# Closing pair: last Winograd product and output tail split into column quarters and spread over the vector, scalar and Pool engines

A Trainium2 kernel in raw Bass, reviewed for correctness before it was run.

## The reference

~~~python
import numpy as np
import jax
import jax.numpy as jnp
def _softmax(x, axis=-1):
    return jax.nn.softmax(x, axis=axis)
def _gelu(x):
    return jax.nn.gelu(x, approximate=True)
def _silu(x):
    return jax.nn.silu(x)
def _sigmoid(x):
    return jax.nn.sigmoid(x)
def _layernorm(x, axis=-1, eps=1e-05):
    m = jnp.mean(x, axis=axis, keepdims=True)
    v = jnp.var(x, axis=axis, keepdims=True)
    return (x - m) / jnp.sqrt(v + eps)
def _scatter_add(tgt, idx, src, axis=0):
    return tgt.at[idx].add(src)
def _segment_sum(src, seg, n):
    return jax.ops.segment_sum(src, seg, n)
kernel_name = 'mk_adaln_ffn_d1_seqx_r4_145234'
def setup_inputs(seed: int=0):
    np.random.seed(seed)
    _w = jnp.asarray
    def _rec_inputs():
        import jax
        import jax.numpy as jnp
        _rk = jax.random.key(seed)
        x = -7.109e-05 + 0.9999 * jax.random.normal(jax.random.fold_in(_rk, 1), (128, 64, 1024), jnp.float32)
        _lenS = 64 - jax.random.randint(jax.random.fold_in(_rk, 7), (128,), 0, max(1, 64 // 4) + 1, jnp.int32)
        _lenS2 = 64 - jax.random.randint(jax.random.fold_in(_rk, 8), (128,), 0, max(1, 64 // 4) + 1, jnp.int32)
        itok_B_0_15 = jax.random.randint(jax.random.fold_in(_rk, 11), (128,), 0, 16, jnp.int32)
        return (x, itok_B_0_15)
    x, itok_B_0_15 = _rec_inputs()
    def _L0_cond_setup():
        import jax, jax.numpy as jnp
        import numpy as np
        NUM_CONDITIONS = 16
        IN_CH = 64
        OUT_CH = 64
        B = 64
        T = 1024
        key = jax.random.key(seed)
        k_x, k_w, k_c = jax.random.split(key, 3)
        x = jax.random.normal(k_x, (B, IN_CH, T), dtype=jnp.float32)
        bound = float(np.sqrt(6.0 / IN_CH))
        weights = jax.random.uniform(k_w, (NUM_CONDITIONS, IN_CH, OUT_CH), dtype=jnp.float32, minval=-bound, maxval=bound)
        condition = jax.random.randint(k_c, (B,), 0, NUM_CONDITIONS, dtype=jnp.int64)
        return {'x': x, 'weights': weights, 'condition': condition}
    _L0_cond_all = _L0_cond_setup()
    _L0_cond_in = {k: v for k, v in _L0_cond_all.items() if k in ('weights',)}
    del _L0_cond_all
    def _L0_ffn_setup():
        import jax, jax.numpy as jnp
        import numpy as np
        C_CLAMP = 0.5
        EPS = 1e-06
        key = jax.random.key(seed)
        ks = jax.random.split(key, 6)
        B_, S, D, O, R, E = (4, 512, 1024, 1024, 16, 8)
        x = jax.random.normal(ks[0], (B_, S, D), dtype=jnp.float32)
        W = jax.random.normal(ks[1], (O, D), dtype=jnp.float32) * (1.0 / np.sqrt(D))
        b = jax.random.normal(ks[2], (O,), dtype=jnp.float32) * 0.01
        A = jax.random.normal(ks[3], (E, D, R), dtype=jnp.float32) * (1.0 / np.sqrt(D))
        Bm = jax.random.normal(ks[4], (E, R, O), dtype=jnp.float32) * (1.0 / np.sqrt(R))
        p_scores = jax.random.uniform(ks[5], (E,), dtype=jnp.float32)
        return {'x': x, 'W': W, 'b': b, 'A': A, 'B': Bm, 'p_scores': p_scores}
    _L0_ffn_all = _L0_ffn_setup()
    _L0_ffn_in = {k: v for k, v in _L0_ffn_all.items() if k in ('W', 'b', 'A', 'B', 'p_scores')}
    del _L0_ffn_all
    return {'x': x, 'itok_B_0_15': itok_B_0_15, 'L0_cond_weights': _L0_cond_in['weights'], 'L0_ffn_W': _L0_ffn_in['W'], 'L0_ffn_b': _L0_ffn_in['b'], 'L0_ffn_A': _L0_ffn_in['A'], 'L0_ffn_B': _L0_ffn_in['B'], 'L0_ffn_p_scores': _L0_ffn_in['p_scores']}
def reference(x, itok_B_0_15, L0_cond_weights, L0_ffn_W, L0_ffn_b, L0_ffn_A, L0_ffn_B, L0_ffn_p_scores):
    import jax
    import jax.numpy as jnp
    def _L0_cond_ref(x, weights, condition):
        import jax, jax.numpy as jnp
        import numpy as np
        NUM_CONDITIONS = 16
        IN_CH = 64
        OUT_CH = 64
        B = 64
        T = 1024
        W = weights[condition]
        return jnp.einsum('bct,bcd->bdt', x, W)
    def _L0_ffn_ref(x, W, b, A, B, p_scores):
        import jax, jax.numpy as jnp
        import numpy as np
        C_CLAMP = 0.5
        EPS = 1e-06
        z = jnp.einsum('bsd,od->bso', x, W) + b
        u = jnp.einsum('bsd,edr->ebsr', x, A)
        m = jnp.einsum('ebsr,ero,e->bso', u, B, p_scores)
        norm_z = jnp.linalg.norm(z, axis=-1, keepdims=True)
        norm_m = jnp.linalg.norm(m, axis=-1, keepdims=True)
        gamma = jnp.minimum(C_CLAMP * norm_z / (norm_m + EPS), 1.0)
        return z + gamma * m
    x = x + _L0_ffn_ref(_L0_cond_ref(x, L0_cond_weights, itok_B_0_15), L0_ffn_W, L0_ffn_b, L0_ffn_A, L0_ffn_B, L0_ffn_p_scores)
    return x
_drawn_inputs = setup_inputs
def setup_inputs(seed=0):
    import zlib
    import numpy as np
    out = dict(_drawn_inputs(seed))
    spreads = {}
    factors = {'L0_ffn_b': 8.0}
    for name, (base, spread) in spreads.items():
        noise = np.random.default_rng([zlib.crc32(name.encode()), seed]).standard_normal(out[name].shape)
        drawn = base * np.exp(spread * noise) if base else spread * noise
        out[name] = jnp.asarray(drawn.astype(out[name].dtype))
    for name, factor in factors.items():
        out[name] = (out[name] * factor).astype(out[name].dtype)
    return out
~~~

## The kernel before

This version passed the check below.

Parts that the change does not touch are left out, as marked.

~~~python
import concourse.bass as bass
from concourse import mybir
from contextlib import ExitStack
def conditioned_clamped_low_rank_linear_kernel(
    nc: bass.Bass,
    x: bass.AP,
    condition: bass.AP,
    cond_w: bass.AP,
    w: bass.AP,
    b: bass.AP,
    a: bass.AP,
    bm: bass.AP,
    p_scores: bass.AP,
    out: bass.AP,
):
    fp32 = mybir.dt.float32
    fp32r = mybir.dt.float32r
    bf16 = mybir.dt.bfloat16
    i32 = mybir.dt.int32
    ALU = mybir.AluOpType
    ACT = mybir.ActivationFunctionType
    B, C, D = x.shape
    E = cond_w.shape[1]
    _, X, R = a.shape
    P = 128
    PER = P // C
    TILES = B // PER
    PAIRS = TILES // 2
    KC = D // P
    HC = KC // 2
    H = D // 2
    XR = X * R
    WARM = 8
    STEPS = PAIRS // 2
    CLAMP, EPS = 0.5, 1e-6
    W11, W21, W22, T1, T2, T3, T4 = range(7)
    W12 = T4
    W_ORDER = (W11, W12, W21, W22)
    T_ORDER = (T4, T2, T1, T3)
    S1, S2, S3, S4 = range(4)
    S_ORDER = (S2, S3, S1, S4)
# ... lines 42 to 47 left out
    with ctx:
        def sb(name, shape, dt):
            return ctx.enter_context(nc.sbuf_tensor(name, shape, dt))
        def pb(name, shape):
            return ctx.enter_context(nc.psum_tensor(name, shape, fp32))
        def sem(name):
            return ctx.enter_context(nc.semaphore(name))
        with ExitStack() as loaded:
            w_hi_raw, w_lo_raw = (loaded.enter_context(nc.sbuf_tensor(name, [P, 7, HC, H], fp32))
                                  for name in ("w_hi_raw", "w_lo_raw"))
            a_lo_raw = loaded.enter_context(nc.sbuf_tensor("a_lo_raw", [P, KC, XR], fp32))
            b_lo_raw = loaded.enter_context(nc.sbuf_tensor("b_lo_raw", [P, D], fp32))
            u_raw = loaded.enter_context(nc.sbuf_tensor("u_raw", [P, 2 * P], fp32))
# ... lines 61 to 64 left out
        u_lo = sb("u_lo", [P, 2 * P], fp32r)
        a_hi = sb("a_hi", [P, KC, XR], fp32r)
        b_hi = sb("b_hi", [P, D], fp32r)
        bias = sb("bias", [P, 3, H], fp32)
        mixer = sb("mixer", [P, 2, P], fp32)
        x_in = sb("x_in", [P, 4, D], fp32)
        y = sb("y", [P, KC, 2, 2 * P], fp32r)
        s_hi = sb("s_hi", [P, 4, HC, P], fp32r)
        s_lo = sb("s_lo", [P, 4, HC, P], fp32r)
        s14 = sb("s14", [P, 2, HC, P], fp32)
        s23 = sb("s23", [P, 2, HC, P], fp32)
        u_hi = sb("u_hi", [P, 2 * P], fp32r)
        z0 = sb("z0", [P, 2, D], fp32)
        z1 = sb("z1", [P, D], fp32)
        squares = sb("squares", [P, D], bf16)
        cond_ids = sb("cond_ids", [1, B], i32)
        stats = sb("stats", [P, 24], fp32)
        half = stats[:, 0:1]
        p_col = stats[:, 1:2]
        table_out = stats[:, 2:3]
        z11_sq, z12_sq = stats[:, 3:4], stats[:, 4:5]
        def stat(n, r):
            return stats[:, 6 + 2 * n + r:7 + 2 * n + r]
        Z_SQ, M_SQ, NORM_Z, NORM_M, TWICE_M, HALF_OVER_M, GAMMA = range(7)
        y_hi, y_lo = y[:, :, 0, :], y[:, :, 1, :]
        lo, up_ = slice(0, H), slice(H, D)
        idle = squares[:, lo]
        raw11 = w_hi_raw[:, T1, :, :]
        raw12 = w_lo_raw[:, T1, :, :]
        raw21 = w_hi_raw[:, T3, :, :]
        raw22 = w_lo_raw[:, T2, :, :]
        raw = {W11: raw11, W12: raw12, W21: raw21, W22: raw22}
        raw_t = {T1: raw12, T2: raw22, T3: w_lo_raw[:, T3, :, :], T4: raw21}
        a_raw = a_lo_raw[:, :, :]
        b_raw = b_lo_raw[:, :]
        mix_ps = pb("mix_ps", [P, 2, H])
        a_ps = pb("a_ps", [P, H])
        b_ps = pb("b_ps", [P, H])
        c_ps = pb("c_ps", [P, H])
        m_ps = pb("m_ps", [P, D])
        u_ps = pb("u_ps", [P, H])
        m_last_ps = mix_ps[:, :, :].rearrange("p h n -> p (h n)")
        x_loaded = [sem(f"x_loaded{s}") for s in range(4)]
        mixer_loaded = [sem(f"mixer_loaded{r}") for r in range(2)]
        out0_stored = sem("out0_stored")
        out1_stored = sem("out1_stored")
        w_loaded = {n: [sem(f"w{name}_{k}_loaded") for k in range(HC)]
                    for n, name in ((W11, "11"), (W12, "12"), (W21, "21"), (W22, "22"))}
# ... lines 113 to 154 left out
        z22_ready = sem("z22_ready")
        z11_squared = sem("z11_squared")
        z12_squared = sem("z12_squared")
        z1_squared = sem("z1_squared")
        m_squared = [sem(f"m{r}_squared") for r in range(2)]
        z0_sum_ready = sem("z0_sum_ready")
        norm_z_ready = [sem(f"norm_z{r}_ready") for r in range(2)]
        norm_m_ready = [sem(f"norm_m{r}_ready") for r in range(2)]
        residual0_ready = sem("residual0_ready")
        residual1_ready = sem("residual1_ready")
        u_done = sem("u_done")
        u_copied = sem("u_copied")
        u_summed = sem("u_summed")
        u_hi_ready = sem("u_hi_ready")
        u_lo_ready = sem("u_lo_ready")
        m_done = [sem(f"m{r}_done") for r in range(2)]
        twice_m_ready = [sem(f"twice_m{r}_ready") for r in range(2)]
        over_m_ready = [sem(f"over_m{r}_ready") for r in range(2)]
        gamma_ready = [sem(f"gamma{r}_ready") for r in range(2)]
        out0_ready = sem("out0_ready")
        out1_ready = sem("out1_ready")
        def steps(engine, step):
            step(0, True, False)
            with engine.Fori(1, STEPS - 1) as i:
                step(i, False, False)
            step(STEPS - 1, False, True)
        def halves(t, h):
            return 2 * t + h + 1
        def s_count(p, n):
            return 4 * (p - 1) + S_ORDER.index(n) + 1
        def w_count(n, k):
            return HC * W_ORDER.index(n) + k + 1
        def t_count(n, g):
            return 2 * T_ORDER.index(n) + g + 1
        def chunks(operand, g):
            return operand[:, 2 * g:2 * g + 2, :]
        def y_part(tile, r, h):
            return tile[:, h * HC:(h + 1) * HC, r * P:(r + 1) * P]
        def mixed(h):
            return mix_ps[:, h, :].rearrange("p (k n) -> p k n", k=HC)
        def mixed_1(h):
            return m_ps[:, h * H:(h + 1) * H].rearrange("p (k n) -> p k n", k=HC)
        def first_condition(engine, t, q):
# ... lines 198 to 207 left out
        def _(sp):
# ... lines 209 to 217 left out
            sp.dma_start(cond_ids[:, :], condition.rearrange("(o n) -> o n", o=1)).then_inc(ids_loaded, 16)
            sp.dma_start(x_in[:, 0, :], x_tiles[0]).then_inc(x_loaded[0], 16)
            sp.wait_ge(mixer_zeroed, 1)
            sp.wait_ge(ids_loaded, 16)
            sp.dma_start(first_mixer(0, 0), cond_block(first_condition(sp, 0, 0))).then_inc(mixer_loaded[0], 16)
            sp.dma_start(x_in[:, 1, :], x_tiles[1]).then_inc(x_loaded[1], 16)
            sp.dma_start(first_mixer(1, 0), cond_block(first_condition(sp, 1, 0))).then_inc(mixer_loaded[1], 16)
            load_w(W11, (2, 3))
# ... lines 226 to 234 left out
            for r in range(2):
                sp.dma_start(x_in[:, 2 + r, :], x_tiles[2 + r]).then_inc(x_loaded[2 + r], 16)
            sp.wait_ge(ids_loaded, 16)
            for r in range(2):
                sp.wait_ge(mix_done, halves(r, 1))
                load_mixer(2 + r, r)
            def step(i, first, last):
                for j in range(2):
# ... lines 243 to 246 left out
                    if first:
                        sp.wait_ge(residual0_ready, 2)
                        sp.dma_start(x_in[:, 0, :], x_tiles[4]).then_inc(x_loaded[0], 16)
                        sp.wait_ge(mix_done, halves(2, 1))
                        load_mixer(4, 0)
# ... lines 252 to 259 left out
                    if not first and not closing:
                        sp.wait_ge(residual0_ready, 2 * p)
                        sp.dma_start(x_in[:, 2 * (1 - j), :], x_tiles[2 * p + 2]
                                     ).then_inc(x_loaded[2 * (1 - j)], 16)
                        load_mixer(2 * p + 2, 0)
                    sp.wait_ge(out0_ready, p)
                    sp.dma_start(out_tiles[2 * p - 2], z0[:, 1 - j, :]).then_inc(out0_stored, 16)
            steps(sp, step)
            for h, c in enumerate((lo, up_)):
                sp.wait_ge(out1_ready, PAIRS + h)
                sp.dma_start(out_tiles[TILES - 1][:, c], z1[:, c]).then_inc(out1_stored, 16)
            sp.wait_ge(out0_ready, PAIRS)
            sp.dma_start(out_tiles[TILES - 2][:, lo], z0[:, 1, lo]).then_inc(out0_stored, 16)
            sp.wait_ge(out0_stored, 16 * (PAIRS + 1))
            sp.wait_ge(out1_stored, 16 * (PAIRS + 1))
        @block.gpsimd
        def _(pool):
            def make_s1(p):
                pool.wait_ge(s2_made, p)
                nc.gpsimd.tensor_tensor(s14[:, 0, :, :], s23[:, 0, :, :], s14[:, 0, :, :], ALU.add).then_inc(s1_made, 1)
            def make_s4(p):
                pool.wait_ge(s2_made, p)
                nc.gpsimd.tensor_tensor(s14[:, 1, :, :], s14[:, 1, :, :], s23[:, 0, :, :],
                                        ALU.subtract).then_inc(s4_made, 1)
            def residual1(p, slot):
                pool.wait_ge(z1_squared, p + 1)
                nc.gpsimd.tensor_tensor(z1[:, :], z1[:, :], x_in[:, slot, :], ALU.add).then_inc(residual1_ready, 1)
            def residual0(p, par, h):
                cols = slice(h * H, (h + 1) * H)
                pool.wait_ge(z12_squared if h else z11_squared, p + 1)
                nc.gpsimd.tensor_tensor(z0[:, par, cols], z0[:, par, cols], x_in[:, 2 * par, cols],
                                        ALU.add).then_inc(residual0_ready, 1)
            def norm_z0(p):
                pool.wait_ge(z11_squared, p + 1)
                pool.wait_ge(z12_squared, p + 1)
                nc.gpsimd.tensor_tensor(stat(Z_SQ, 0), z11_sq, z12_sq, ALU.add).then_inc(z0_sum_ready, 1)
                pool.wait_ge(z0_sum_ready, p + 1)
                nc.gpsimd.tensor_tensor(stat(NORM_Z, 0), stat(Z_SQ, 0), half, ALU.pow).then_inc(norm_z_ready[0], 1)
            def norm_z1(p):
                pool.wait_ge(z1_squared, p + 1)
                nc.gpsimd.tensor_tensor(stat(NORM_Z, 1), stat(Z_SQ, 1), half, ALU.pow).then_inc(norm_z_ready[1], 1)
            def norm_m(p, r):
                pool.wait_ge(m_squared[r], p + 1)
                nc.gpsimd.tensor_tensor(stat(NORM_M, r), stat(M_SQ, r), half, ALU.pow).then_inc(norm_m_ready[r], 1)
            nc.gpsimd.memset(squares[:, :], 0.0).then_inc(idle_set, 1)
            nc.gpsimd.memset(half, 0.5).then_inc(half_set, 1)
            pool.wait_ge(half_set, 1)
            def step(i, first, last):
                for j in range(2):
                    p = 2 * i + j
                    opening = first and j == 0
                    if first and j == 1:
                        norm_z1(0)
                        norm_m(0, 1)
                        norm_z0(0)
                    elif not opening:
                        norm_z1(p - 1)
                        residual1(p - 1, 2 * (1 - j) + 1)
                        norm_m(p - 1, 1)
                        make_s1(p)
                        norm_z0(p - 1)
                        residual0(p - 1, 1 - j, 1)
                        make_s4(p)
                    if not opening:
                        residual0(p, j, 0)
                        norm_m(p - 1, 0)
            steps(pool, step)
            norm_m(PAIRS - 1, 1)
            norm_z1(PAIRS - 1)
            norm_m(PAIRS - 1, 0)
            norm_z0(PAIRS - 1)
        @block.scalar
        def _(act):
            def split_w(n, chunks_of_w=range(HC)):
                for k in chunks_of_w:
                    act.wait_ge(w_loaded[n][k], 16)
                    nc.scalar.copy(w_hi[:, n, k, :], raw[n][:, k, :]).then_inc(w_hi_ready, 1)
            def split_t(n, g):
                act.wait_ge({T1: t1_made, T2: t2_made, T3: t3_made, T4: t4_made}[n], g + 1)
                if n == T4:
                    act.wait_ge(plain_done, 4)
                elif n == T1:
                    act.wait_ge(w_lo_ready, w_count(W11, HC - 1))
                elif n == T3:
                    act.wait_ge(t_lo_ready, t_count(T4, g))
                nc.scalar.copy(chunks(w_hi[:, n, :, :], g), chunks(raw_t[n], g)).then_inc(t_hi_ready, 1)
            def split_y(t, r, h, source=mixed):
                act.wait_ge(mix_done, halves(t, h))
                nc.scalar.copy(y_part(y_hi, r, h), source(h)).then_inc(y_hi_ready, 1)
            def copy_y(p, h, first):
                if not first:
                    act.wait_ge(s_lo_ready, s_count(p - 1, S4 if h else S1))
                nc.scalar.copy(s14[:, h, :, :], mixed(h)).then_inc(y_copied, 1)
            def split_s(p, n, first=False):
                act.wait_ge({S1: s1_made, S2: s2_made, S3: s3_made, S4: s4_made}[n], p)
                if not first:
                    act.wait_ge(p_done[{S1: 5, S2: 6, S3: 7, S4: 3}[n]], p - 1)
                nc.scalar.copy(s_hi[:, n, :, :], s_raw(n)).then_inc(s_hi_ready, 1)
            def copy_u(p, first):
                act.wait_ge(u_done, p + 1)
# ... lines 360 to 365 left out
            def square_z11(p, par, opening):
                act.wait_ge(z11_ready, p + 1)
                if not opening:
                    act.wait_ge(z12_squared, p)
                    act.wait_ge(m_squared[1], p)
                    act.wait_ge(z0_sum_ready, p)
                nc.scalar.activation(squares[:, lo], z0[:, par, lo], ACT.Square,
                                     accum_out=z11_sq).then_inc(z11_squared, 1)
            def square_z12(p, par, before):
                act.wait_ge(z12_ready, p + 1)
                act.wait_ge(before, p + 1)
                nc.scalar.activation(squares[:, lo], z0[:, par, up_], ACT.Square,
                                     accum_out=z12_sq).then_inc(z12_squared, 1)
            def square_z1(p, opening):
                act.wait_ge(z21_ready, p + 1)
                act.wait_ge(z22_ready, p + 1)
                if opening:
                    act.wait_ge(z12_squared, 1)
                else:
                    act.wait_ge(m_squared[0], p)
                    act.wait_ge(norm_z_ready[1], p)
                nc.scalar.activation(squares[:, :], z1[:, :], ACT.Square,
                                     accum_out=stat(Z_SQ, 1)).then_inc(z1_squared, 1)
            def square_m1(p, opening):
                act.wait_ge(m_done[1], p + 1)
# ... lines 391 to 393 left out
                nc.scalar.activation(squares[:, :], m_ps[:, :], ACT.Square,
                                     accum_out=stat(M_SQ, 1)).then_inc(m_squared[1], 1)
            def square_m0(p, first):
                act.wait_ge(m_done[0], p + 1)
                act.wait_ge(z11_squared, p + 2)
                if not first:
                    act.wait_ge(norm_m_ready[0], p)
                nc.scalar.activation(squares[:, :], m_ps[:, :], ACT.Square,
                                     accum_out=stat(M_SQ, 0)).then_inc(m_squared[0], 1)
            act.dma_start(raw11[:, 0, :], w_blocks[W11][0]).then_inc(w_loaded[W11][0], 16)
            act.wait_ge(half_set, 1)
            nc.scalar.activation(table_out, half, ACT.Square).then_inc(table_loaded, 1)
            act.wait_ge(mixer_zeroed, 1)
            act.wait_ge(ids_loaded, 16)
# ... lines 408 to 470 left out
                            split_y(2 * p + 3, 1, h)
                    if not closing:
                        square_z1(p, False)
                        square_m1(p, False)
            steps(act, step)
            act.wait_ge(m_done[1], PAIRS)
            act.wait_ge(m_squared[0], PAIRS - 1)
            act.wait_ge(norm_m_ready[1], PAIRS - 1)
            nc.scalar.activation(squares[:, :], m_ps[:, :], ACT.Square,
                                 accum_out=stat(M_SQ, 1)).then_inc(m_squared[1], 1)
            act.wait_ge(z21_ready, PAIRS)
            act.wait_ge(z22_ready, PAIRS)
            act.wait_ge(m_squared[1], PAIRS)
            act.wait_ge(norm_z_ready[1], PAIRS - 1)
            nc.scalar.activation(squares[:, :], z1[:, :], ACT.Square,
                                 accum_out=stat(Z_SQ, 1)).then_inc(z1_squared, 1)
            act.wait_ge(m_done[0], PAIRS)
            act.wait_ge(z1_squared, PAIRS)
            act.wait_ge(norm_m_ready[0], PAIRS - 1)
            nc.scalar.activation(squares[:, :], m_last_ps, ACT.Square,
                                 accum_out=stat(M_SQ, 0)).then_inc(m_squared[0], 1)
            square_z12(PAIRS - 1, 1, m_squared[0])
            act.wait_ge(out0_ready, PAIRS + 1)
            act.dma_start(out_tiles[TILES - 2][:, up_], z0[:, 1, up_]).then_inc(out0_stored, 16)
        @block.vector
        def _(dve):
            def split_w(n, chunks_of_w=range(HC)):
                for k in chunks_of_w:
                    dve.wait_ge(w_hi_ready, w_count(n, k))
                    nc.vector.tensor_tensor(w_lo[:, n, k, :], raw[n][:, k, :], w_hi[:, n, k, :].bitcast(fp32),
                                            ALU.subtract).then_inc(w_lo_ready, 1)
            def make_t3(g):
                nc.vector.tensor_tensor(chunks(raw_t[T3], g), chunks(raw22, g), chunks(raw12, g), ALU.subtract
                                        ).then_inc(t3_made, 1)
            def make_t1(g):
                dve.wait_ge(t3_made, g + 1)
                dve.wait_ge(w_lo_ready, w_count(W12, 2 * g + 1))
                nc.vector.tensor_tensor(chunks(raw_t[T1], g), chunks(raw12, g), chunks(raw11, g), ALU.subtract
                                        ).then_inc(t1_made, 1)
            def make_t2(g):
                dve.wait_ge(t1_made, g + 1)
                dve.wait_ge(w_lo_ready, w_count(W22, 2 * g + 1))
                nc.vector.tensor_tensor(chunks(raw_t[T2], g), chunks(raw22, g), chunks(raw_t[T1], g), ALU.subtract
                                        ).then_inc(t2_made, 1)
# ... lines 515 to 519 left out
            def split_t(n, g):
# ... lines 521 to 525 left out
                nc.vector.tensor_tensor(chunks(w_lo[:, n, :, :], g), chunks(raw_t[n], g),
                                        chunks(w_hi[:, n, :, :], g).bitcast(fp32), ALU.subtract
                                        ).then_inc(t_lo_ready, 1)
            def split_y(p, r, h, opening=False, source=mixed):
                dve.wait_ge(y_hi_ready, halves(2 * p + r, h))
                if r == 0 and not opening:
# ... lines 532 to 549 left out
            def sum_u(p):
                dve.wait_ge(u_copied, p + 1)
                nc.vector.tensor_tensor(u_raw[:, :], u_ps[:, 0:2 * P], u_raw[:, :], ALU.add).then_inc(u_summed, 1)
            def split_u(p):
                dve.wait_ge(u_hi_ready, p + 1)
                nc.vector.tensor_tensor(u_lo[:, :], u_raw[:, :], u_hi[:, :].bitcast(fp32),
                                        ALU.subtract).then_inc(u_lo_ready, 1)
            def make_gamma(p, r):
# ... lines 558 to 560 left out
                dve.wait_ge(twice_m_ready[r], p + 1)
                nc.vector.reciprocal(stat(HALF_OVER_M, r), stat(TWICE_M, r)).then_inc(over_m_ready[r], 1)
                dve.wait_ge(norm_z_ready[r], p + 1)
                dve.wait_ge(over_m_ready[r], p + 1)
                nc.vector.tensor_scalar(stat(GAMMA, r), stat(NORM_Z, r), stat(HALF_OVER_M, r), 1.0, ALU.mult,
                                        ALU.min).then_inc(gamma_ready[r], 1)
            def add_m0(p, par):
                dve.wait_ge(gamma_ready[0], p + 1)
                dve.wait_ge(residual0_ready, 2 * p + 2)
                nc.vector.scalar_tensor_tensor(out=z0[:, par, :], in0=m_ps[:, :], scalar=stat(GAMMA, 0), in1=z0[:, par, :],
                                               op0=ALU.mult, op1=ALU.add).then_inc(out0_ready, 1)
            def add_m1(p):
                dve.wait_ge(gamma_ready[1], p + 1)
                dve.wait_ge(residual1_ready, p + 1)
                nc.vector.scalar_tensor_tensor(out=z1[:, :], in0=m_ps[:, :], scalar=stat(GAMMA, 1), in1=z1[:, :],
                                               op0=ALU.mult, op1=ALU.add).then_inc(out1_ready, 1)
            def make_u2(p, par):
                dve.wait_ge(p_done[6], p)
                dve.wait_ge(p1_biased, p)
                nc.vector.tensor_tensor(z0[:, par, up_], b_ps[:, :], z0[:, par, up_], ALU.add).then_inc(u2_ready, 1)
            def make_u3(p, par):
                dve.wait_ge(p_done[7], p)
                dve.wait_ge(u2_ready, p)
                nc.vector.tensor_tensor(z1[:, up_], b_ps[:, :], z0[:, par, up_], ALU.add).then_inc(u3_ready, 1)
            def make_z11(p, par):
                dve.wait_ge(p_done[2], p)
                nc.vector.tensor_tensor(z0[:, par, lo], b_ps[:, :], bias[:, 0, :], ALU.add).then_inc(z11_ready, 1)
            def make_z12(p, par):
                dve.wait_ge(p_done[3], p)
                nc.vector.tensor_tensor(z0[:, par, up_], c_ps[:, :], z0[:, par, up_], ALU.add).then_inc(z12_ready, 1)
            def make_z22(p):
                dve.wait_ge(p_done[5], p)
                nc.vector.tensor_tensor(z1[:, up_], c_ps[:, :], z1[:, up_], ALU.add).then_inc(z22_ready, 1)
            def add_p4_bias(p):
                dve.wait_ge(p_done[4], p)
                dve.wait_ge(out1_stored, 16 * p)
                nc.vector.tensor_tensor(z1[:, lo], a_ps[:, :], bias[:, 2, :], ALU.add).then_inc(p4_biased, 1)
# ... lines 598 to 623 left out
            dve.wait_ge(plain_done, 6)
            nc.vector.tensor_tensor(z1[:, lo], a_ps[:, :], bias[:, 0, :], ALU.add).then_inc(z21_ready, 1)
            make_t2(0)
            sum_u(0)
            make_t2(1)
            split_u(0)
            dve.wait_ge(plain_done, 7)
            nc.vector.tensor_tensor(z0[:, 0, up_], c_ps[:, :], bias[:, 1, :], ALU.add).then_inc(z12_ready, 1)
            make_t4(0)
            for h in range(2):
                split_y(1, 0, h)
            make_t4(1)
            dve.wait_ge(plain_done, 8)
            nc.vector.tensor_tensor(z1[:, up_], m_ps[:, lo], bias[:, 1, :], ALU.add).then_inc(z22_ready, 1)
            dve.wait_ge(z11_squared, 1)
            dve.wait_ge(z12_squared, 1)
            nc.vector.tensor_tensor(z0[:, 0, :], z0[:, 0, :], x_in[:, 0, :], ALU.add).then_inc(residual0_ready, 2)
            split_t(T4, 0)
            split_t(T4, 1)
# ... lines 643 to 648 left out
            dve.wait_ge(z1_squared, 1)
            nc.vector.tensor_tensor(z1[:, :], z1[:, :], x_in[:, 1, :], ALU.add).then_inc(residual1_ready, 1)
            make_gamma(0, 1)
            add_m1(0)
            split_t(T2, 1)
            split_s(1, S2)
            dve.wait_ge(s2_made, 1)
            nc.vector.tensor_tensor(s14[:, 0, :, :], s23[:, 0, :, :], s14[:, 0, :, :], ALU.add).then_inc(s1_made, 1)
            split_t(T1, 0)
            make_z11(1, 1)
# ... lines 659 to 669 left out
            def step(i, first, last):
                for j in range(2):
# ... lines 672 to 697 left out
                    dve.wait_ge(u3_ready, p)
                    nc.vector.tensor_tensor(z1[:, lo], z1[:, lo], z1[:, up_], ALU.add).then_inc(z21_ready, 1)
                    dve.wait_ge(z21_ready, p + 1)
                    make_z22(p)
                    if not closing:
                        split_y(p + 1, 1, 0)
                        make_s3(p + 1, False)
                        split_y(p + 1, 1, 1)
                        make_s2(p + 1, False)
            steps(dve, step)
            dve.wait_ge(z21_ready, PAIRS)
            dve.wait_ge(z22_ready, PAIRS)
            nc.vector.tensor_tensor(x_in[:, 3, :], z1[:, :], x_in[:, 3, :], ALU.add).then_inc(residual1_ready, 1)
            make_gamma(PAIRS - 1, 1)
            def close_1(c):
                nc.vector.scalar_tensor_tensor(out=z1[:, c], in0=m_ps[:, c], scalar=stat(GAMMA, 1), in1=x_in[:, 3, c],
                                               op0=ALU.mult, op1=ALU.add).then_inc(out1_ready, 1)
            dve.wait_ge(z1_squared, PAIRS)
            dve.wait_ge(gamma_ready[1], PAIRS)
            dve.wait_ge(residual1_ready, PAIRS)
            close_1(lo)
            make_z12(PAIRS - 1, 1)
            close_1(up_)
            dve.wait_ge(z12_ready, PAIRS)
            nc.vector.tensor_tensor(x_in[:, 2, up_], z0[:, 1, up_], x_in[:, 2, up_], ALU.add).then_inc(residual0_ready, 1)
            make_gamma(PAIRS - 1, 0)
            dve.wait_ge(gamma_ready[0], PAIRS)
            dve.wait_ge(residual0_ready, 2 * PAIRS)
            for c, x_sum in ((lo, z0[:, 1, lo]), (up_, x_in[:, 2, up_])):
                nc.vector.scalar_tensor_tensor(out=z0[:, 1, c], in0=m_last_ps[:, c], scalar=stat(GAMMA, 0), in1=x_sum,
                                               op0=ALU.mult, op1=ALU.add).then_inc(out0_ready, 1)
        @block.tensor
        def _(pe):
            def mix(r, slot, h, source=mixed):
                for k in range(HC):
                    made = nc.tensor.matmul(source(h)[:, k, :],
                                            x_in[:, slot, (h * HC + k) * P:(h * HC + k + 1) * P],
                                            mixer[:, r, :], start=True, stop=True)
                made.then_inc(mix_done, 1)
            def product(bank, hi, lo_, n, start=True, stop=True, w_arrives=False, group_open=False):
                for k in range(HC):
                    if w_arrives:
                        pe.wait_ge(w_hi_ready, w_count(n, k))
                        pe.wait_ge(w_lo_ready, w_count(n, k))
                    passes = [(hi, w_hi), (hi, w_lo), (lo_, w_hi)]
                    for i, (left, right) in enumerate(passes):
                        summed = nc.tensor.matmul(bank, left[:, k, :], right[:, n, k, :],
                                                  start=(start and k == 0 and i == 0),
                                                  stop=(stop and k == HC - 1 and i == 2),
                                                  skip_group_check=stop and not start and not group_open)
                return summed
            def product_y(bank, r, h, n, start=True):
                return product(bank[:, :], y_part(y_hi, r, h), y_part(y_lo, r, h), n, start)
            def product_s(bank, s, n, start=True):
                return product(bank[:, :], s_hi[:, s, :, :], s_lo[:, s, :, :], n, start)
            def plain(bank, r, h, n):
                product(bank, y_part(y_hi, r, h), y_part(y_lo, r, h), n, h == 0, h == 1, r == 0, True
                        ).then_inc(plain_done, 1)
            def y_ready(t, h):
                pe.wait_ge(y_hi_ready, halves(t, h))
                pe.wait_ge(y_lo_ready, halves(t, h))
            def s_ready(p, n):
                pe.wait_ge(s_hi_ready, s_count(p, n))
                pe.wait_ge(s_lo_ready, s_count(p, n))
            def u_ready(p):
                pe.wait_ge(u_hi_ready, p + 1)
                pe.wait_ge(u_lo_ready, p + 1)
            def down(p):
                def both(k):
                    return nc.tensor.matmul(u_ps[:, :], a_hi[:, k, :], y[:, k, :, :], start=(k == 0), stop=(k == KC - 1))
                both(0)
                for k in range(KC):
                    nc.tensor.matmul(u_ps[:, 0:2 * P], a_lo[:, k, :], y[:, k, 0, :], start=False, stop=False)
                for k in range(1, HC):
                    both(k)
                pe.wait_ge(y_lo_ready, halves(2 * p + 1, 1))
                for k in range(HC, KC):
                    summed = both(k)
                summed.then_inc(u_done, 1)
            def up(r, m):
                part = slice(r * P, (r + 1) * P)
                passes = [(u_hi, b_hi), (u_hi, b_lo), (u_lo, b_hi)]
                for n, (left, right) in enumerate(passes):
                    for h in range(2):
                        c = slice(h * H, (h + 1) * H)
                        summed = nc.tensor.matmul(m[:, c], left[:, part], right[:, c], start=(n == 0), stop=(n == 2))
                summed.then_inc(m_done[r], 1)
            def mix_next_0(i, j, p):
                pe.wait_ge(x_loaded[2 * (1 - j)], 16 * (i + j + 1))
# ... lines 787 to 833 left out
            def step(i, first, last):
                for j in range(2):
# ... lines 836 to 842 left out
                    else:
                        pe.wait_ge(u3_ready, p - 1)
                    product_y(b_ps, 0, 0, W11).then_inc(p_done[1], 1)
                    pe.wait_ge(y_hi_ready, halves(2 * p + 1, 1))
                    pe.wait_ge(y_lo_ready, halves(2 * p + 1, 0))
                    down(p)
                    pe.wait_ge(p1_biased, p)
                    product_y(b_ps, 0, 1, W21, False).then_inc(p_done[2], 1)
                    pe.wait_ge(out1_ready, p)
                    up(0, m_ps)
# ... lines 853 to 856 left out
                    else:
                        pe.wait_ge(p4_biased, p - 1)
                    product_y(a_ps, 1, 1, T4).then_inc(p_done[4], 1)
                    s_ready(p, S2)
                    if first:
                        pe.wait_ge(t_hi_ready, t_count(T2, 1))
                        pe.wait_ge(t_lo_ready, t_count(T2, 1))
                    pe.wait_ge(z11_ready, p + 1)
                    product_s(b_ps, S2, T2).then_inc(p_done[6], 1)
                    if not closing:
                        mix_next_0(i, j, p)
                    s_ready(p, S1)
                    if first:
                        pe.wait_ge(t_hi_ready, t_count(T1, 1))
                        pe.wait_ge(t_lo_ready, t_count(T1, 1))
                    pe.wait_ge(z12_ready, p)
                    product_s(c_ps, S1, T1).then_inc(p_done[5], 1)
                    s_ready(p, S3)
                    if first:
                        pe.wait_ge(t_hi_ready, t_count(T3, 1))
                        pe.wait_ge(t_lo_ready, t_count(T3, 1))
                    pe.wait_ge(u2_ready, p)
                    product_s(b_ps, S3, T3).then_inc(p_done[7], 1)
                    if not closing:
                        mix_next_1(i, j, p)
                    u_ready(p)
                    pe.wait_ge(out0_ready, p)
                    up(1, m_ps)
                    if closing:
                        up(0, m_last_ps)
                    s_ready(p, S4)
                    pe.wait_ge(z22_ready, p + 1)
                    product_s(c_ps, S4, W22, False).then_inc(p_done[3], 1)
            steps(pe, step)
_INS = ['x', 'itok_B_0_15', 'L0_cond_weights', 'L0_ffn_W', 'L0_ffn_b', 'L0_ffn_A', 'L0_ffn_B', 'L0_ffn_p_scores']
def kernel(**inputs):
    import numpy as _np
    import concourse.bacc as _bacc
    from concourse import mybir as _mybir
    from concourse.bass_utils import run_bass_kernel_spmd as _run
    nc = _bacc.Bacc("TRN2", target_bir_lowering=False, num_devices=1)
    arrays, args = {}, []
    laid_out = dict(inputs)
    laid_out['L0_ffn_W'] = _np.transpose(inputs['L0_ffn_W'])
    laid_out['L0_ffn_A'] = _np.transpose(inputs['L0_ffn_A'], (1, 0, 2))
    laid_out['L0_cond_weights'] = _np.transpose(inputs['L0_cond_weights'], (1, 0, 2))
    for name in _INS:
        a = _np.ascontiguousarray(laid_out[name])
        arrays[f"in_{name}_dram"] = a
        args.append(nc.dram_tensor(f"in_{name}_dram", a.shape, _mybir.dt.from_np(a.dtype), kind="ExternalInput").ap())
    shape = inputs['x'].shape
    args.append(nc.dram_tensor("out_0_dram", shape, _mybir.dt.float32, kind="ExternalOutput").ap())
    conditioned_clamped_low_rank_linear_kernel(nc, *args)
    r = _run(nc, [arrays], core_ids=[0])
    return r.results[0]["out_0_dram"]
~~~

## The change

The change shortens the tail after the last pair. The final S4 product into `c_ps` is issued as two 256-column halves, so that the bias sum and squares of the third quarter can start while the tensor engine is still on the fourth. The sum of the `z11` and `z12` squares moves to the vector engine. The fourth quarter of the last output is scaled by gamma on the scalar engine and added to its residual on Pool, while the vector engine finishes the lower half and the third quarter.

~~~diff
--- before.py
+++ after.py
@@ -82,13 +82,16 @@
         half = stats[:, 0:1]
         p_col = stats[:, 1:2]
         table_out = stats[:, 2:3]
         z11_sq, z12_sq = stats[:, 3:4], stats[:, 4:5]
+        z12_last_sq, z0_part = stats[:, 5:6], stats[:, 20:21]
         def stat(n, r):
             return stats[:, 6 + 2 * n + r:7 + 2 * n + r]
         Z_SQ, M_SQ, NORM_Z, NORM_M, TWICE_M, HALF_OVER_M, GAMMA = range(7)
         y_hi, y_lo = y[:, :, 0, :], y[:, :, 1, :]
         lo, up_ = slice(0, H), slice(H, D)
+        Q = H // 2
+        third, fourth = slice(H, H + Q), slice(H + Q, D)
         idle = squares[:, lo]
         raw11 = w_hi_raw[:, T1, :, :]
         raw12 = w_lo_raw[:, T1, :, :]
         raw21 = w_hi_raw[:, T3, :, :]
@@ -172,8 +175,10 @@
         over_m_ready = [sem(f"over_m{r}_ready") for r in range(2)]
         gamma_ready = [sem(f"gamma{r}_ready") for r in range(2)]
         out0_ready = sem("out0_ready")
         out1_ready = sem("out1_ready")
+        z0_part_ready = sem("z0_part_ready")
+        scaled_ready = sem("scaled_ready")
         def steps(engine, step):
             step(0, True, False)
             with engine.Fori(1, STEPS - 1) as i:
                 step(i, False, False)
@@ -326,9 +331,13 @@
             steps(pool, step)
             norm_m(PAIRS - 1, 1)
             norm_z1(PAIRS - 1)
             norm_m(PAIRS - 1, 0)
-            norm_z0(PAIRS - 1)
+            pool.wait_ge(z0_sum_ready, PAIRS)
+            nc.gpsimd.tensor_tensor(stat(NORM_Z, 0), stat(Z_SQ, 0), half, ALU.pow).then_inc(norm_z_ready[0], 1)
+            pool.wait_ge(scaled_ready, 1)
+            pool.wait_ge(residual0_ready, 2 * PAIRS + 1)
+            nc.gpsimd.tensor_tensor(z0[:, 1, fourth], z0[:, 1, fourth], x_in[:, 2, fourth], ALU.add).then_inc(out0_ready, 1)
         @block.scalar
         def _(act):
             def split_w(n, chunks_of_w=range(HC)):
                 for k in chunks_of_w:
@@ -488,10 +497,19 @@
             act.wait_ge(z1_squared, PAIRS)
             act.wait_ge(norm_m_ready[0], PAIRS - 1)
             nc.scalar.activation(squares[:, :], m_last_ps, ACT.Square,
                                  accum_out=stat(M_SQ, 0)).then_inc(m_squared[0], 1)
-            square_z12(PAIRS - 1, 1, m_squared[0])
-            act.wait_ge(out0_ready, PAIRS + 1)
+            act.wait_ge(m_squared[0], PAIRS)
+            act.wait_ge(z0_sum_ready, PAIRS - 1)
+            act.wait_ge(z12_ready, PAIRS)
+            nc.scalar.activation(squares[:, 0:Q], z0[:, 1, third], ACT.Square, accum_out=z12_sq).then_inc(z12_squared, 1)
+            act.wait_ge(z12_ready, PAIRS + 1)
+            nc.scalar.activation(squares[:, Q:H], z0[:, 1, fourth], ACT.Square,
+                                 accum_out=z12_last_sq).then_inc(z12_squared, 1)
+            act.wait_ge(gamma_ready[0], PAIRS)
+            nc.scalar.activation(z0[:, 1, fourth], m_last_ps[:, fourth], ACT.Copy, scale=stat(GAMMA, 0)
+                                 ).then_inc(scaled_ready, 1)
+            act.wait_ge(out0_ready, PAIRS + 2)
             act.dma_start(out_tiles[TILES - 2][:, up_], z0[:, 1, up_]).then_inc(out0_stored, 16)
         @block.vector
         def _(dve):
             def split_w(n, chunks_of_w=range(HC)):
@@ -715,16 +733,25 @@
             dve.wait_ge(z1_squared, PAIRS)
             dve.wait_ge(gamma_ready[1], PAIRS)
             dve.wait_ge(residual1_ready, PAIRS)
             close_1(lo)
-            make_z12(PAIRS - 1, 1)
+            for n, (c, p3_c) in enumerate(((third, slice(0, Q)), (fourth, slice(Q, H)))):
+                dve.wait_ge(p_done[3], PAIRS - 1 + n)
+                nc.vector.tensor_tensor(z0[:, 1, c], c_ps[:, p3_c], z0[:, 1, c], ALU.add).then_inc(z12_ready, 1)
+            dve.wait_ge(z11_squared, PAIRS)
+            dve.wait_ge(z12_squared, PAIRS)
+            nc.vector.tensor_tensor(z0_part, z11_sq, z12_sq, ALU.add).then_inc(z0_part_ready, 1)
+            for n, c in enumerate((third, fourth)):
+                dve.wait_ge(z12_ready, PAIRS + n)
+                nc.vector.tensor_tensor(x_in[:, 2, c], z0[:, 1, c], x_in[:, 2, c], ALU.add).then_inc(residual0_ready, 1)
+            dve.wait_ge(z0_part_ready, 1)
+            dve.wait_ge(z12_squared, PAIRS + 1)
+            nc.vector.tensor_tensor(stat(Z_SQ, 0), z0_part, z12_last_sq, ALU.add).then_inc(z0_sum_ready, 1)
             close_1(up_)
-            dve.wait_ge(z12_ready, PAIRS)
-            nc.vector.tensor_tensor(x_in[:, 2, up_], z0[:, 1, up_], x_in[:, 2, up_], ALU.add).then_inc(residual0_ready, 1)
             make_gamma(PAIRS - 1, 0)
             dve.wait_ge(gamma_ready[0], PAIRS)
-            dve.wait_ge(residual0_ready, 2 * PAIRS)
-            for c, x_sum in ((lo, z0[:, 1, lo]), (up_, x_in[:, 2, up_])):
+            dve.wait_ge(residual0_ready, 2 * PAIRS + 1)
+            for c, x_sum in ((lo, z0[:, 1, lo]), (third, x_in[:, 2, third])):
                 nc.vector.scalar_tensor_tensor(out=z0[:, 1, c], in0=m_last_ps[:, c], scalar=stat(GAMMA, 0), in1=x_sum,
                                                op0=ALU.mult, op1=ALU.add).then_inc(out0_ready, 1)
         @block.tensor
         def _(pe):
@@ -733,24 +760,24 @@
                     made = nc.tensor.matmul(source(h)[:, k, :],
                                             x_in[:, slot, (h * HC + k) * P:(h * HC + k + 1) * P],
                                             mixer[:, r, :], start=True, stop=True)
                 made.then_inc(mix_done, 1)
-            def product(bank, hi, lo_, n, start=True, stop=True, w_arrives=False, group_open=False):
+            def product(bank, hi, lo_, n, start=True, stop=True, w_arrives=False, group_open=False, c=slice(0, H)):
                 for k in range(HC):
                     if w_arrives:
                         pe.wait_ge(w_hi_ready, w_count(n, k))
                         pe.wait_ge(w_lo_ready, w_count(n, k))
                     passes = [(hi, w_hi), (hi, w_lo), (lo_, w_hi)]
                     for i, (left, right) in enumerate(passes):
-                        summed = nc.tensor.matmul(bank, left[:, k, :], right[:, n, k, :],
+                        summed = nc.tensor.matmul(bank, left[:, k, :], right[:, n, k, c],
                                                   start=(start and k == 0 and i == 0),
                                                   stop=(stop and k == HC - 1 and i == 2),
                                                   skip_group_check=stop and not start and not group_open)
                 return summed
             def product_y(bank, r, h, n, start=True):
                 return product(bank[:, :], y_part(y_hi, r, h), y_part(y_lo, r, h), n, start)
-            def product_s(bank, s, n, start=True):
-                return product(bank[:, :], s_hi[:, s, :, :], s_lo[:, s, :, :], n, start)
+            def product_s(bank, s, n, start=True, c=slice(0, H)):
+                return product(bank[:, c], s_hi[:, s, :, :], s_lo[:, s, :, :], n, start, c=c)
             def plain(bank, r, h, n):
                 product(bank, y_part(y_hi, r, h), y_part(y_lo, r, h), n, h == 0, h == 1, r == 0, True
                         ).then_inc(plain_done, 1)
             def y_ready(t, h):
@@ -885,9 +912,13 @@
                     if closing:
                         up(0, m_last_ps)
                     s_ready(p, S4)
                     pe.wait_ge(z22_ready, p + 1)
-                    product_s(c_ps, S4, W22, False).then_inc(p_done[3], 1)
+                    if closing:
+                        for c in (slice(0, Q), slice(Q, H)):
+                            product_s(c_ps, S4, W22, False, c).then_inc(p_done[3], 1)
+                    else:
+                        product_s(c_ps, S4, W22, False).then_inc(p_done[3], 1)
             steps(pe, step)
 _INS = ['x', 'itok_B_0_15', 'L0_cond_weights', 'L0_ffn_W', 'L0_ffn_b', 'L0_ffn_A', 'L0_ffn_B', 'L0_ffn_p_scores']
 def kernel(**inputs):
     import numpy as _np
~~~

## The check

The check is the build for the chip, then a run in the instruction-level simulator with its race detector on. The run must end, and the outputs must be finite and agree with the reference within bounds. The ways it can end:

A. it passes
B. a data race: two accesses to the same memory (SBUF, PSUM or DRAM) that nothing orders, a PSUM bank conflict among them
C. a semaphore race: a wait that different increments can meet, or an increment or clear that is not ordered with a wait and can change what the wait sees
D. deadlock or hang: instructions wait on each other for ever, whether the build finds the cycle, the simulator stops, or the run times out
E. NaN or inf turns up in an output or on the way
F. wrong values: finite, but they differ from the reference by more than the check allows
G. a read of memory that was never written or still holds another tile's data, or an access out of bounds
H. the build refuses the kernel: no space, an operand or instruction that the hardware rules do not allow, or a check of the builder such as low-precision accumulation
I. the chip stops the program with an error

## The review, before the run

Numbers used: TILES=64, PAIRS=32, H=512, Q=256. The closing trip is p=31.

**`out0_ready` (least trusted).** Before the tail, `add_m0` for p=0..30 has raised it to 31. The tail now has three increments. DVE adds one for `lo` and one for `third`. Pool adds one for `fourth`, through `z0[:, 1, fourth], z0[:, 1, fourth], x_in[:, 2, fourth], ALU.add).then_inc(out0_ready, 1)`.

ACT waits for `PAIRS + 2` = 34, which needs all three and is sound. SP is unchanged: `sp.wait_ge(out0_ready, PAIRS)` waits for 32 and then stores `z0[:, 1, lo]`. Before the change only DVE raised this semaphore, so 32 meant that `lo` was done.

Now Pool's increment can also make 32. Pool waits for `scaled_ready` (ACT's copy after gamma) and `residual0_ready` at 65. Neither depends on DVE's `lo` instruction, which itself starts only after gamma. DVE's `lo` does not wait for Pool either.

By timing, `lo` probably wins: about 0.66 µs from PSUM, against an ACT copy followed by a two-input Pool add. No semaphore enforces that. If Pool came first, the DMA would read `z0[:, 1, lo]` while DVE writes it.

**`c_ps` bank.** It is 512 fp32 wide, exactly one 2 KiB bank. After the first half, `p_done[3]` is 31 and DVE reads `c_ps[:, 0:Q]`. PE goes straight on with matmuls into `c_ps[:, Q:H]`, without waiting for DVE.

The bytes are disjoint, but bank and quadrants are the same. The Trainium skill's PSUM page says such pairs collide even on disjoint columns, and asks for guards by bank. A detector that works by bank reports this earlier than the semaphore; one that works by bytes does not.

ACT's read of `m_last_ps[:, fourth]` and DVE's read of `third` also share a bank with no order between them. Both are reads.

**Other semaphores.**
- `p_done[3]`: 30 after p=30, then 31 and 32, matching `PAIRS - 1 + n`.
- `z12_ready`: 31, then 32 and 33 from DVE alone. ACT's waits for 32 and 33 match.
- `z12_squared`: 32 and 33 from ACT alone. DVE's waits match.
- `residual0_ready`: DVE's opening gives 2 and Pool gives 61, so 63. The tail adds 2, giving 65. Both waits for 65 need every increment. `add_m0(30)` at 62 precedes the tail in DVE order.
- `z0_sum_ready`: Pool's 31 come first, because DVE waits for `z11_squared` at 32 and `square_z11(31)` waited for 31. DVE makes the 32nd, and Pool waits for it.
- `out0_stored`: 31 stores plus two make 33, matching `16 * (PAIRS + 1)`.

**Buffers.**
- `stats` columns 5 and 20 are free: `stat` covers 6..19 and the tensor has 24 columns.
- `z12_sq` is rewritten after `z0_sum_ready` 31, so Pool's old read is done.
- `Z_SQ` is rewritten by DVE after `make_gamma(30, 0)` waited for Pool's power.
- `squares[:, 0:Q]` and `squares[:, Q:H]` are disjoint, and both follow the `m_squared[0]` wait.
- ACT overwrites `z0[:, 1, fourth]` only after gamma. That follows its own square, and DVE's residual read in DVE order.
- Pool's add waits for both the scaled product and the residual.

**Values and builder rules.** The halves use `start=False` onto the S1·T1 product, whose written-bits are set over the whole bank. `skip_group_check` stays true. The `right[:, n, k, c]` slices line up with the bank slices. Gamma times `m` plus (z + x) is the same formula. A Copy activation with a per-partition scale is an ordinary form, and Pool touches no PSUM.

**Deadlock.** The chain runs third, square, partial sum, fourth square, `Z_SQ`, Pool power, gamma, ACT scale, Pool add. It has no cycle: both `z12_ready` increments precede DVE's first wait on the tail's `z12_squared`.

The ambiguous wait is a fault whatever the granularity of the memory check. The bank conflict depends on that granularity.

Chances: A 10%, B 36%, C 46%, D 2%, E 1%, F 1%, G 1%, H 2%, I 1%.

Forecast: C

## The result

The version failed with a data race.

~~~text
PsumBankConflict: PSUM bank conflict (core 0): DVE READ(c_ps) and the earlier PE WRITE(c_ps) both use PSUM bank 4, partitions 0-31, and nothing orders them: the earlier instruction is PE instruction #4128 and engine DVE is only synchronized with PE instructions through #4116. Two engines may not access one 2048-byte PSUM bank within the same 32-partition quadrant at the same time, reads included and whether or not their bytes overlap (here partitions 0-127 on PE and 0-127 on DVE): the bank is one single-ported RAM per partition and the hardware does not arbitrate. On trn2 the NEFF runs to completion and NRT reports TRAINIUM_NC_ERROR_TYPE_PSUM_COLLISION (NRT_EXEC_COMPLETED_WITH_ERR, code 1004), a colliding read can return corrupted data and a colliding Activation or DVE write is mostly dropped; measured for every pairing of a PE write, an Activation read or write and a DVE read or write in one block, clean across quadrants and across banks. Order the two with a semaphore wait, or put them on different banks. (neuron-cc's scheduler fences such pairs, in a pass concourse does not run; Tile serializes the accesses to each PSUM bank.)
Prior Instruction I-2824 :  PE Matmult out=[dt.float32@c_ps_set+256:[[512, 128], [1, 256]]] in=[dt.float32r@w_hi_set+5888:[[14336, 128], [1, 256]], dt.float32r@s_lo_set+1920:[[2048, 128], [1, 128]]] start_tensor_calc=False stop_tensor_calc=True tile_size=(128, 128) tile_position=(0, 0)  update:S[p3_done]++1
Current Instruction I-1683 : DVE TensorTensor wait:S[p3_done]>=31 out=[dt.float32@z0_set+1536:[[2048, 128], [1, 256]]] in=[dt.float32@c_ps_set:[[512, 128], [1, 256]], dt.float32@z0_set+1536:[[2048, 128], [1, 256]]] op=AluOpType.add  update:S[z12_ready]++1
~~~

## The repair

A later version passed the same check. Against the failing version:

~~~diff
--- before.py
+++ after.py
@@ -171,19 +171,19 @@
         u_hi_ready = sem("u_hi_ready")
         u_lo_ready = sem("u_lo_ready")
         m_done = [sem(f"m{r}_done") for r in range(2)]
         twice_m_ready = [sem(f"twice_m{r}_ready") for r in range(2)]
         over_m_ready = [sem(f"over_m{r}_ready") for r in range(2)]
         gamma_ready = [sem(f"gamma{r}_ready") for r in range(2)]
         out0_ready = sem("out0_ready")
         out1_ready = sem("out1_ready")
         z0_part_ready = sem("z0_part_ready")
-        scaled_ready = sem("scaled_ready")
+        z12_p5_added = sem("z12_p5_added")
         def steps(engine, step):
             step(0, True, False)
             with engine.Fori(1, STEPS - 1) as i:
                 step(i, False, False)
             step(STEPS - 1, False, True)
         def halves(t, h):
             return 2 * t + h + 1
         def s_count(p, n):
             return 4 * (p - 1) + S_ORDER.index(n) + 1
@@ -328,21 +328,18 @@
                     if not opening:
                         residual0(p, j, 0)
                         norm_m(p - 1, 0)
             steps(pool, step)
             norm_m(PAIRS - 1, 1)
             norm_z1(PAIRS - 1)
             norm_m(PAIRS - 1, 0)
             pool.wait_ge(z0_sum_ready, PAIRS)
             nc.gpsimd.tensor_tensor(stat(NORM_Z, 0), stat(Z_SQ, 0), half, ALU.pow).then_inc(norm_z_ready[0], 1)
-            pool.wait_ge(scaled_ready, 1)
-            pool.wait_ge(residual0_ready, 2 * PAIRS + 1)
-            nc.gpsimd.tensor_tensor(z0[:, 1, fourth], z0[:, 1, fourth], x_in[:, 2, fourth], ALU.add).then_inc(out0_ready, 1)
         @block.scalar
         def _(act):
             def split_w(n, chunks_of_w=range(HC)):
                 for k in chunks_of_w:
                     act.wait_ge(w_loaded[n][k], 16)
                     nc.scalar.copy(w_hi[:, n, k, :], raw[n][:, k, :]).then_inc(w_hi_ready, 1)
             def split_t(n, g):
                 act.wait_ge({T1: t1_made, T2: t2_made, T3: t3_made, T4: t4_made}[n], g + 1)
                 if n == T4:
@@ -499,22 +496,19 @@
             nc.scalar.activation(squares[:, :], m_last_ps, ACT.Square,
                                  accum_out=stat(M_SQ, 0)).then_inc(m_squared[0], 1)
             act.wait_ge(m_squared[0], PAIRS)
             act.wait_ge(z0_sum_ready, PAIRS - 1)
             act.wait_ge(z12_ready, PAIRS)
             nc.scalar.activation(squares[:, 0:Q], z0[:, 1, third], ACT.Square, accum_out=z12_sq).then_inc(z12_squared, 1)
             act.wait_ge(z12_ready, PAIRS + 1)
             nc.scalar.activation(squares[:, Q:H], z0[:, 1, fourth], ACT.Square,
                                  accum_out=z12_last_sq).then_inc(z12_squared, 1)
-            act.wait_ge(gamma_ready[0], PAIRS)
-            nc.scalar.activation(z0[:, 1, fourth], m_last_ps[:, fourth], ACT.Copy, scale=stat(GAMMA, 0)
-                                 ).then_inc(scaled_ready, 1)
-            act.wait_ge(out0_ready, PAIRS + 2)
+            act.wait_ge(out0_ready, PAIRS + 1)
             act.dma_start(out_tiles[TILES - 2][:, up_], z0[:, 1, up_]).then_inc(out0_stored, 16)
         @block.vector
         def _(dve):
             def split_w(n, chunks_of_w=range(HC)):
                 for k in chunks_of_w:
                     dve.wait_ge(w_hi_ready, w_count(n, k))
                     nc.vector.tensor_tensor(w_lo[:, n, k, :], raw[n][:, k, :], w_hi[:, n, k, :].bitcast(fp32),
                                             ALU.subtract).then_inc(w_lo_ready, 1)
             def make_t3(g):
@@ -717,46 +711,49 @@
                     nc.vector.tensor_tensor(z1[:, lo], z1[:, lo], z1[:, up_], ALU.add).then_inc(z21_ready, 1)
                     dve.wait_ge(z21_ready, p + 1)
                     make_z22(p)
                     if not closing:
                         split_y(p + 1, 1, 0)
                         make_s3(p + 1, False)
                         split_y(p + 1, 1, 1)
                         make_s2(p + 1, False)
             steps(dve, step)
+            dve.wait_ge(p_done[5], PAIRS - 1)
+            nc.vector.tensor_tensor(z0[:, 1, third], c_ps[:, 0:Q], z0[:, 1, third], ALU.add).then_inc(z12_p5_added, 1)
             dve.wait_ge(z21_ready, PAIRS)
             dve.wait_ge(z22_ready, PAIRS)
             nc.vector.tensor_tensor(x_in[:, 3, :], z1[:, :], x_in[:, 3, :], ALU.add).then_inc(residual1_ready, 1)
             make_gamma(PAIRS - 1, 1)
             def close_1(c):
                 nc.vector.scalar_tensor_tensor(out=z1[:, c], in0=m_ps[:, c], scalar=stat(GAMMA, 1), in1=x_in[:, 3, c],
                                                op0=ALU.mult, op1=ALU.add).then_inc(out1_ready, 1)
             dve.wait_ge(z1_squared, PAIRS)
             dve.wait_ge(gamma_ready[1], PAIRS)
             dve.wait_ge(residual1_ready, PAIRS)
             close_1(lo)
-            for n, (c, p3_c) in enumerate(((third, slice(0, Q)), (fourth, slice(Q, H)))):
+            dve.wait_ge(z12_p5_added, 1)
+            for n, (c, p3) in enumerate(((third, a_ps[:, 0:Q]), (fourth, c_ps[:, Q:H]))):
                 dve.wait_ge(p_done[3], PAIRS - 1 + n)
-                nc.vector.tensor_tensor(z0[:, 1, c], c_ps[:, p3_c], z0[:, 1, c], ALU.add).then_inc(z12_ready, 1)
+                nc.vector.tensor_tensor(z0[:, 1, c], p3, z0[:, 1, c], ALU.add).then_inc(z12_ready, 1)
             dve.wait_ge(z11_squared, PAIRS)
             dve.wait_ge(z12_squared, PAIRS)
             nc.vector.tensor_tensor(z0_part, z11_sq, z12_sq, ALU.add).then_inc(z0_part_ready, 1)
             for n, c in enumerate((third, fourth)):
                 dve.wait_ge(z12_ready, PAIRS + n)
                 nc.vector.tensor_tensor(x_in[:, 2, c], z0[:, 1, c], x_in[:, 2, c], ALU.add).then_inc(residual0_ready, 1)
             dve.wait_ge(z0_part_ready, 1)
             dve.wait_ge(z12_squared, PAIRS + 1)
             nc.vector.tensor_tensor(stat(Z_SQ, 0), z0_part, z12_last_sq, ALU.add).then_inc(z0_sum_ready, 1)
             close_1(up_)
             make_gamma(PAIRS - 1, 0)
             dve.wait_ge(gamma_ready[0], PAIRS)
             dve.wait_ge(residual0_ready, 2 * PAIRS + 1)
-            for c, x_sum in ((lo, z0[:, 1, lo]), (third, x_in[:, 2, third])):
+            for c, x_sum in ((lo, z0[:, 1, lo]), (up_, x_in[:, 2, up_])):
                 nc.vector.scalar_tensor_tensor(out=z0[:, 1, c], in0=m_last_ps[:, c], scalar=stat(GAMMA, 0), in1=x_sum,
                                                op0=ALU.mult, op1=ALU.add).then_inc(out0_ready, 1)
         @block.tensor
         def _(pe):
             def mix(r, slot, h, source=mixed):
                 for k in range(HC):
                     made = nc.tensor.matmul(source(h)[:, k, :],
                                             x_in[:, slot, (h * HC + k) * P:(h * HC + k + 1) * P],
                                             mixer[:, r, :], start=True, stop=True)
@@ -908,20 +905,22 @@
                         mix_next_1(i, j, p)
                     u_ready(p)
                     pe.wait_ge(out0_ready, p)
                     up(1, m_ps)
                     if closing:
                         up(0, m_last_ps)
                     s_ready(p, S4)
                     pe.wait_ge(z22_ready, p + 1)
                     if closing:
-                        for c in (slice(0, Q), slice(Q, H)):
-                            product_s(c_ps, S4, W22, False, c).then_inc(p_done[3], 1)
+                        pe.wait_ge(p4_biased, p)
+                        product_s(a_ps, S4, W22, True, slice(0, Q)).then_inc(p_done[3], 1)
+                        pe.wait_ge(z12_p5_added, 1)
+                        product_s(c_ps, S4, W22, False, slice(Q, H)).then_inc(p_done[3], 1)
                     else:
                         product_s(c_ps, S4, W22, False).then_inc(p_done[3], 1)
             steps(pe, step)
 _INS = ['x', 'itok_B_0_15', 'L0_cond_weights', 'L0_ffn_W', 'L0_ffn_b', 'L0_ffn_A', 'L0_ffn_B', 'L0_ffn_p_scores']
 def kernel(**inputs):
     import numpy as _np
     import concourse.bacc as _bacc
     from concourse import mybir as _mybir
     from concourse.bass_utils import run_bass_kernel_spmd as _run
~~~

## Which parts matter

Each of these was run through the same check:

- only the part of the repair at lines 337 to 339 (from `pool.wait_ge(scaled_ready, 1)`) of the failing version: failed with a data race, as before
- only the part of the repair at lines 508 to 511 (from `act.wait_ge(gamma_ready[0], PAIRS)`) of the failing version: failed with a data race, as before
- the repair without its part at lines 726 to 726 (from `dve.wait_ge(z21_ready, PAIRS)`) of the failing version: deadlocked ("DeadlockException: Deadlock detected! / simulate(): machine quiescent with 34 timeline(s) still parked — deadlock: /   core 0 I-1114: parked on DeviceAcquire { device: Engine { engine: Activation, component: WAIT_STAGE }, role: OTHER, parts: DeviceParts { mask: 65535, mode: 0 } }")
- the repair without its part at lines 737 to 739 (from `for n, (c, p3_c) in enumerate(((third, slice(0, Q)), (fourth, slice(Q,`) of the failing version: failed with a data race, as before
- the repair without its part at lines 753 to 918 (from `for c, x_sum in ((lo, z0[:, 1, lo]), (third, x_in[:, 2, third])):`) of the failing version: failed with a data race ("PsumBankConflict: PSUM bank conflict (core 0): PE WRITE(c_ps) and the earlier DVE READ(c_ps) both use PSUM bank 4, partitions 0-31, and nothing orders them: the earlier instruction is DVE instruction #918 and engine PE is only synchronized with DVE instructions through #917. Two engines may not access one 2048-byte PSUM bank within the same 32-partition quadrant at the same time, reads included and whether or not their bytes overlap (here partitions 0-127 on DVE and 0-127 on PE): the bank is one single-ported RAM per partition and the hardware does not a")

## Why

**The fault.** The closing trip issues the last product as two halves of one bank: `for c in (slice(0, Q), slice(Q, H)):` with `product_s(c_ps, S4, W22, False, c).then_inc(p_done[3], 1)`. `c_ps` is 512 fp32 columns wide, which is one 2 KiB bank. After the first half `p_done[3]` reaches 31. That releases DVE's `dve.wait_ge(p_done[3], PAIRS - 1 + n)` at n=0, and DVE reads `c_ps[:, 0:Q]`. PE goes on writing `c_ps[:, Q:H]` and waits for nothing from DVE.

The tool's numbers fit. Each half is HC=4 chunks times 3 passes, so 12 matmuls. DVE is synchronized through #4116, and the unordered write is #4128, exactly 12 later. #4128 is therefore the last matmul of the second half, as its `c_ps_set+256` output and its increment of `p3_done` confirm. The waiting DVE instruction carries `wait:S[p3_done]>=31`. In this run the write had come before the read, but no semaphore made it so. Before the change, 31 meant that the whole product was done.

**What removes it.** Three pieces of the repair work together.

- PE sends the third quarter to another bank, `product_s(a_ps, S4, W22, True, slice(0, Q))`, after `pe.wait_ge(p4_biased, p)`, so that DVE's last shown read of `a_ps` is over. The fourth quarter stays in `c_ps`, behind `pe.wait_ge(z12_p5_added, 1)`.
- DVE takes the S1·T1 part out of `c_ps[:, 0:Q]` early, after `p_done[5]`, and raises `z12_p5_added`.
- DVE's loop reads the third quarter from `a_ps[:, 0:Q]`.

At 31 DVE now touches a bank that PE has left, and at 32 it reads `c_ps` after PE's last write. The sum is the same: z0 plus the S1·T1 part plus the S4·W22 part. This is a cure, not a silencing.

The runs show that each piece is needed.

- Without the changed DVE loop (737 to 739), the race stays as before.
- Without lines 753 to 918, the early read of `c_ps` is unordered with PE's later write. The tool names that mirrored pair. The part also holds the change of the output loop, but the message concerns `c_ps`, so the PE lines account for it.
- Without the early add (726), the run deadlocks. In code order, DVE waits at `dve.wait_ge(z12_p5_added, 1)` after `close_1(lo)`, and PE waits on the same semaphore after the `a_ps` half. The only line that raises it is gone. The tool's excerpt names only a parked Activation instruction.

**What is not the cause.** Removing the Pool add alone, or the ACT scaling alone, left the race as before. Those parts, and the return to `up_` in the output loop, do not touch `c_ps`.

They do remove two other doubtful places. ACT's read of `m_last_ps[:, fourth]` and DVE's read of `third` share a bank with nothing shown to order them. SP's `sp.wait_ge(out0_ready, PAIRS)` could be met by Pool's increment instead of the one for `lo`. Both come after gamma, which needs `z0_sum_ready` and hence the `c_ps` reads, so the run stopped before reaching them.

**Not settled.** Whether the check would have reported either of those two was not run. The repair with the Pool and ACT parts kept was not run, nor was making both DVE quarters wait for `PAIRS`, which would order the `c_ps` pair but give up the overlap.

## On a chip

Yes, if the two accesses overlap in time, which the split invites. The Trainium skill's PSUM page says that a PE write and a VectorE read of one bank and quadrant collide even on disjoint columns: the run ends with status 1004 and the read can return wrong data, and the tool message says the same. How often they would overlap on silicon here is not shown.

## The review in hindsight

The review named the cause exactly: "PE goes straight on with matmuls into `c_ps[:, Q:H]`, without waiting for DVE", with the same bank and quadrants. It then chose C, at 46% against 36% for B.

The step that went wrong was "The bank conflict depends on that granularity". It treated bank or byte granularity as open, although it had just cited the skill page, which settles it for the chip: disjoint columns of one bank collide. The check's own list also counts a PSUM bank conflict under B.

Order also favoured B. SP's count of 32 on `out0_ready` needs gamma. Gamma needs `norm_z_ready[0]`, which needs the 32nd `z0_sum_ready`, which DVE raises only after both `c_ps` reads. The bank conflict therefore lies strictly upstream of the ambiguous wait and could be ranked first from the code alone.

A second slip was to dismiss ACT's and DVE's reads of `m_last_ps` with "Both are reads". The same page lists a ScalarE read against a VectorE read as a collision.

The semaphore counts for `p_done[3]` and `z12_ready` were right.

## What to carry to other kernels

When a matmul product is split by columns so that a reader can start early, check whether the pieces share a PSUM bank. A semaphore on the first piece orders the bytes, but not the next piece's writes to the same bank and quadrants. Check that the early piece is in another bank, or that every later write to the bank is ordered after the read, and count two readers on different engines as a pair too. If a piece moves to another bank, check also that the bank's earlier readers are done and that a partial sum left in the old bank is still added, by a read ordered before the next write there. When several faults are in view, follow the dependencies to see which must be reached first.
